# A change to a kernel

A Trainium2 kernel in raw Bass. Each change is traced through the code before it is run; then its result is given, and at the end why.

## The inputs

From the reference program:

~~~python
kernel_name = 'mk_prb_d1_jaxref_r8_9fe5c6'
~~~

The reference program's inputs, by name, type and shape:

~~~text
L0_attn_x: float32 [32, 256, 128]
L0_attn_Wq: float32 [128, 128]
L0_attn_bq: float32 [128]
L0_attn_Wk: float32 [128, 128]
L0_attn_bk: float32 [128]
L0_attn_Wv: float32 [128, 128]
L0_attn_bv: float32 [128]
L0_attn_Wo: float32 [128, 128]
L0_attn_bo: float32 [128]
L0_attn_Wt: float32 [128, 1]
L0_attn_bt: float32 [1]
L0_attn_Wg: float32 [128, 128]
L0_attn_bg: float32 [128]
L0_ffn_weight: float32 [128, 128]
~~~

## The kernel

This version passes the check below.

~~~python
from contextlib import ExitStack
import concourse.bass as bass
from concourse import mybir
P = 128
F32 = mybir.dt.float32
BF16 = mybir.dt.bfloat16
ALU = mybir.AluOpType
ACT = mybir.ActivationFunctionType
AX = mybir.AxisListType
B, S, D = 32, 256, 128
H, DH = 16, 8
KEEP = S // 4
T = S // P
PARTS = 3
STACK = PARTS * PARTS * DH
EPS_LN = 1e-5
NORM_FLOOR = 1e-12
Q_SCALE = 0.25
REMOVED = -4.0
IS_REMOVED = -2.0
N_DMA_STACK = 2 * PARTS * PARTS
def build(nc, x, Wq, bq, Wk, bk, Wv, bv, Wo, bo, Wt, bt, Wg, bg, Wf, out):
    ctx = ExitStack()
    with ctx:
        def sb(name, shape, dt=F32):
            return ctx.enter_context(nc.sbuf_tensor(name, shape, dt))
        def psum(name):
            return ctx.enter_context(nc.psum_tensor(name, [P, 512], F32))
        def sem(name):
            return ctx.enter_context(nc.semaphore(name))
        ident = sb("ident", [P, P])
        w_all = sb("w_all", [P, 4 * D])
        w_ffn_raw = sb("w_ffn_raw", [P, D])
        w_ffn_sign = sb("w_ffn_sign", [P, D])
        w_ffn = sb("w_ffn", [P, D])
        w_o = sb("w_o", [P, D])
        wt_col = sb("wt_col", [P, 1])
        wt_wide = sb("wt_wide", [P, P])
        bias_all = sb("bias_all", [P, 4 * D])
        bias_o = sb("bias_o", [P, T, D])
        bias_t = sb("bias_t", [P, 1])
        ones_col = sb("ones_col", [P, 1])
        neg_half = sb("neg_half", [P, 4 * H])
        x_in = sb("x_in", [P, T, D])
        bn = sb("bn", [P, T, 6])
        mv = sb("mv", [P, T, 2])
        var_eps = sb("var_eps", [P, T])
        rstd0 = sb("rstd0", [P, T])
        rstd_t = sb("rstd_t", [P, T])
        rstd = sb("rstd", [P, T])
        xn = sb("xn", [P, T, D])
        xnT = sb("xnT", [P, S])
        xsum = sb("xsum", [P, 1])
        qkvg = sb("qkvg", [P, T, 4 * D])
        v_ext = sb("v_ext", [P, T, H, DH + 1])
        sq = sb("sq", [P, T, 2 * D])
        norm2 = sb("norm2", [P, T * 2 * H])
        inv0 = sb("inv0", [P, T * 2 * H])
        inv_t = sb("inv_t", [P, T * 2 * H])
        inv = sb("inv", [P, T * 2 * H])
        qkn = sb("qkn", [P, T, 2 * D])
        rest = sb("rest", [P, 2 * S])
        parts = sb("parts", [P, PARTS, 2 * S], BF16)
        q_stack = sb("q_stack", [STACK, H * S], BF16)
        k_stack = sb("k_stack", [STACK, H * S], BF16)
        gate_e = sb("gate_e", [P, T, D])
        gate = sb("gate", [P, T, D])
        temp_w = sb("temp_w", [P, 6])
        exp_scale = sb("exp_scale", [P, 1])
        work = sb("work", [P, T, S])
        top8 = sb("top8", [P, T, 8])
        expd = sb("expd", [P, T, S])
        probs = sb("probs", [P, T, S])
        probsT = sb("probsT", [P, T, S])
        copied_mark = sb("copied_mark", [P, 1])
        rden = sb("rden", [P, T])
        attn = sb("attn", [P, T, D])
        attnT = sb("attnT", [P, S])
        mix = sb("mix", [P, T, D])
        base = sb("base", [P, T, D])
        res = sb("res", [P, T, D])
        p_tr = psum("p_tr")
        p_proj = [psum(f"p_proj{t}") for t in range(T)]
        p_score = [psum(f"p_score{t}") for t in range(T)]
        p_prT = [psum(f"p_prT{t}") for t in range(T)]
        p_small = psum("p_small")
        s_const = sem("s_const")
        s_ident0 = sem("s_ident0")
        s_ident = sem("s_ident")
        s_setup = sem("s_setup")
        s_wfT = sem("s_wfT")
        s_wsign = sem("s_wsign")
        s_x = sem("s_x")
        s_var = sem("s_var")
        s_rstd0 = sem("s_rstd0")
        s_xn = sem("s_xn")
        s_xT = sem("s_xT")
        s_xnT = sem("s_xnT")
        s_xsum = sem("s_xsum")
        s_proj = sem("s_proj")
        s_z = sem("s_z")
        s_qkvg = sem("s_qkvg")
        s_vext = sem("s_vext")
        s_sq = sem("s_sq")
        s_norm2 = sem("s_norm2")
        s_inv0 = sem("s_inv0")
        s_qkn = sem("s_qkn")
        s_qkT = sem("s_qkT")
        s_rest = sem("s_rest")
        s_parts = sem("s_parts")
        s_pchain = sem("s_pchain")
        s_stack = sem("s_stack")
        s_gexp = sem("s_gexp")
        s_tz = sem("s_tz")
        s_texp = sem("s_texp")
        s_escale = sem("s_escale")
        s_fchain = sem("s_fchain")
        s_score = sem("s_score")
        s_copied = sem("s_copied")
        s_exp = sem("s_exp")
        s_hchain = sem("s_hchain")
        s_probs = sem("s_probs")
        s_prT = sem("s_prT")
        s_prTc = sem("s_prTc")
        s_av = sem("s_av")
        s_attn = sem("s_attn")
        s_aT = sem("s_aT")
        s_aTc = sem("s_aTc")
        s_y = sem("s_y")
        s_bchain = sem("s_bchain")
        s_res = sem("s_res")
        s_out = sem("s_out")
        x_v = x.rearrange("b (t p) d -> b p t d", p=P)
        out_v = out.rearrange("b (t p) d -> b p t d", p=P)
        N_CONST = 14
        def chain(eng, semaphore):
            eng.sem_clear(semaphore)
            count = [0]
            def link(ins):
                count[0] += 1
                ins.then_inc(semaphore, 1)
                eng.wait_ge(semaphore, count[0])
            return link
        block = ctx.enter_context(nc.Block())
        @block.sync
        def _(sp):
            for i, w in enumerate((Wq, Wk, Wv, Wg)):
                sp.dma_start(w_all[:, i * D:(i + 1) * D], w).then_inc(s_const, 16)
            for i, v in enumerate((bq, bk, bv, bg)):
                sp.dma_start(bias_all[:, i * D:(i + 1) * D],
                             v.rearrange("(a d) -> a d", a=1).broadcast_to([P, D])).then_inc(s_const, 16)
            for t in range(T):
                sp.dma_start(bias_o[:, t, :], bo.rearrange("(a d) -> a d", a=1).broadcast_to([P, D])).then_inc(s_const, 16)
            sp.dma_start(bias_t[:, :], bt.rearrange("(a d) -> a d", a=1).broadcast_to([P, 1])).then_inc(s_const, 16)
            sp.dma_start(w_o[:, :], Wo).then_inc(s_const, 16)
            sp.dma_start(w_ffn_raw[:, :], Wf).then_inc(s_const, 16)
            sp.dma_start(wt_col[:, :], Wt).then_inc(s_const, 16)
            with sp.Fori(0, B) as b:
                sp.wait_ge(s_res, b)
                sp.dma_start(x_in[:, :, :], x_v[b]).then_inc(s_x, 16)
                sp.wait_ge(s_parts, b + 1)
                for i in range(PARTS):
                    for j in range(PARTS):
                        r0 = (i * PARTS + j) * DH
                        for dst, part, c0 in ((q_stack, i, 0), (k_stack, j, S)):
                            sp.dma_start(dst[r0:r0 + DH, :].rearrange("d (h s) -> d h s", h=H),
                                         parts[:, part, c0:c0 + S]).then_inc(s_stack, 16)
                sp.wait_ge(s_res, b + 1)
                sp.dma_start(out_v[b], res[:, :, :]).then_inc(s_out, 16)
            sp.wait_ge(s_out, 16 * B)
        @block.gpsimd
        def _(pool):
            pool.memset(ident[:, :], 0.0).then_inc(s_ident0, 1)
            pool.wait_ge(s_ident0, 1)
            pool.affine_select(out=ident[:, :], in_=ident[:, :], compare_op=ALU.not_equal, fill=1.0, base=0,
                               pattern=[[-1, P]], channel_multiplier=1).then_inc(s_ident, 1)
            pool.memset(neg_half[:, :], -0.5).then_inc(s_ident, 1)
            pool.memset(ones_col[:, :], 1.0).then_inc(s_ident, 1)
            pool.memset(v_ext[:, :, :, DH:DH + 1], 1.0).then_inc(s_ident, 1)
            pool.wait_ge(s_ident, 4)
            with pool.Fori(0, B) as n:
                link = chain(pool, s_pchain)
                pool.wait_ge(s_var, n + 1)
                pool.tensor_tensor(rstd0[:, :], var_eps[:, :], neg_half[:, 0:T], ALU.pow).then_inc(s_rstd0, 1)
                pool.wait_ge(s_qkvg, 2 * n + 2)
                pool.tensor_tensor(sq[:, :, :], qkvg[:, :, 0:2 * D], qkvg[:, :, 0:2 * D], ALU.mult).then_inc(s_sq, 1)
                pool.wait_ge(s_norm2, n + 1)
                pool.tensor_tensor(inv0[:, :], norm2[:, :], neg_half[:, :], ALU.pow).then_inc(s_inv0, 1)
                pool.wait_ge(s_rest, 2 * n + 2)
                pool.wait_ge(s_stack, 16 * N_DMA_STACK * n)
                for i in range(PARTS - 1):
                    link(pool.tensor_tensor(parts[:, i, :], rest[:, :], ones_col[:, 0:1].broadcast_to([P, 2 * S]), ALU.mult))
                    link(pool.tensor_tensor(rest[:, :], rest[:, :], parts[:, i, :], ALU.subtract))
                pool.tensor_copy(parts[:, PARTS - 1, :], rest[:, :]).then_inc(s_parts, 1)
        @block.tensor
        def _(pe):
            pe.wait_ge(s_const, 16 * N_CONST)
            pe.wait_ge(s_ident, 4)
            pe.transpose(p_tr[:, 0:P], w_ffn_raw[:, :], ident[:, :]).then_inc(s_wfT, 1)
            pe.wait_ge(s_setup, 2)
            with pe.Fori(0, B) as n:
                pe.wait_ge(s_xn, n + 1)
                for t in range(T):
                    mm = pe.transpose(p_tr[:, t * P:(t + 1) * P], xn[:, t, :], ident[:, :])
                mm.then_inc(s_xT, 1)
                pe.wait_ge(s_xnT, n + 1)
                for t in range(T):
                    pe.matmul(p_proj[t][:, :], xnT[:, t * P:(t + 1) * P], w_all[:, :], start=True, stop=True).then_inc(s_proj, 1)
                pe.wait_ge(s_xsum, n + 1)
                pe.matmul(p_small[:, 32:33], wt_wide[:, :], xsum[:, :], start=True, stop=True).then_inc(s_z, 1)
                pe.wait_ge(s_qkn, 2 * n + 2)
                for c in range(2):
                    for t in range(T):
                        mm = pe.transpose(p_tr[:, (c * T + t) * P:(c * T + t + 1) * P], qkn[:, t, c * D:(c + 1) * D], ident[:, :])
                mm.then_inc(s_qkT, 1)
                with pe.Fori(0, H) as h:
                    g = n * H + h
                    pe.wait_ge(s_stack, 16 * N_DMA_STACK * (n + 1))
                    for t in range(T):
                        pe.wait_ge(s_probs, 2 * g + t)
                        pe.wait_ge(s_exp, 2 * g + t)
                        pe.matmul(p_score[t][:, 0:S], q_stack[:, bass.ds(h * S + t * P, P)], k_stack[:, bass.ds(h * S, S)],
                                  start=True, stop=True).then_inc(s_score, 1)
                    for t in range(T):
                        pe.wait_ge(s_probs, 2 * g + t + 1)
                        for j in range(T):
                            mm = pe.transpose(p_prT[t][:, j * P:(j + 1) * P], probs[:, t, j * P:(j + 1) * P], ident[:, :])
                        mm.then_inc(s_prT, 1)
                    for t in range(T):
                        pe.wait_ge(s_prTc, 2 * g + t + 1)
                        pe.wait_ge(s_attn, 2 * g + t)
                        for j in range(T):
                            mm = pe.matmul(p_small[:, 16 * t:16 * t + DH + 1], probsT[:, t, j * P:(j + 1) * P],
                                           v_ext[:, j, bass.ds(h, 1), :], start=(j == 0), stop=(j == T - 1))
                        mm.then_inc(s_av, 1)
                pe.wait_ge(s_attn, 2 * H * (n + 1))
                for t in range(T):
                    mm = pe.transpose(p_tr[:, t * P:(t + 1) * P], attn[:, t, :], ident[:, :])
                mm.then_inc(s_aT, 1)
                for t in range(T):
                    pe.matmul(p_proj[1][:, t * P:(t + 1) * P], xnT[:, t * P:(t + 1) * P], w_ffn[:, :], start=True, stop=True)
                pe.wait_ge(s_aTc, n + 1)
                for t in range(T):
                    mm = pe.matmul(p_proj[0][:, t * P:(t + 1) * P], attnT[:, t * P:(t + 1) * P], w_o[:, :], start=True, stop=True)
                mm.then_inc(s_y, 1)
        @block.scalar
        def _(act):
            act.wait_ge(s_wfT, 1)
            act.activation(w_ffn_sign[:, :], p_tr[:, 0:P], ACT.Sign).then_inc(s_wsign, 1)
            with act.Fori(0, B) as n:
                act.wait_ge(s_xT, n + 1)
                act.copy(xnT[:, :], p_tr[:, 0:S]).then_inc(s_xnT, 1)
                act.wait_ge(s_qkvg, 2 * n + 2)
                act.activation(gate_e[:, :, :], qkvg[:, :, 3 * D:4 * D], ACT.Exp, scale=-1.0).then_inc(s_gexp, 1)
                act.copy(v_ext[:, :, :, 0:DH], qkvg[:, :, 2 * D:3 * D].rearrange("p t (h d) -> p t h d", h=H)).then_inc(s_vext, 1)
                act.wait_ge(s_tz, n + 1)
                act.activation(temp_w[:, 1:2], temp_w[:, 0:1], ACT.Exp, scale=-1.0).then_inc(s_texp, 1)
                act.wait_ge(s_qkT, n + 1)
                act.mul(rest[:, 0:S], p_tr[:, 0:S], Q_SCALE).then_inc(s_rest, 1)
                act.copy(rest[:, S:2 * S], p_tr[:, S:2 * S]).then_inc(s_rest, 1)
                act.wait_ge(s_escale, n + 1)
                with act.Fori(0, H) as h:
                    g = n * H + h
                    for t in range(T):
                        act.wait_ge(s_copied, 2 * g + t + 1)
                        act.wait_ge(s_probs, 2 * g + t)
                        act.activation(expd[:, t, :], p_score[t][:, 0:S], ACT.Exp, scale=exp_scale[:, 0:1]).then_inc(s_exp, 1)
                    for t in range(T):
                        act.wait_ge(s_prT, 2 * g + t + 1)
                        act.copy(probsT[:, t, :], p_prT[t][:, 0:S]).then_inc(s_prTc, 1)
                act.wait_ge(s_aT, n + 1)
                act.copy(attnT[:, :], p_tr[:, 0:S]).then_inc(s_aTc, 1)
        @block.vector
        def _(dve):
            dve.wait_ge(s_const, 16 * N_CONST)
            dve.wait_ge(s_wsign, 1)
            dve.wait_ge(s_ident, 4)
            dve.tensor_tensor(w_ffn[:, :], w_ffn_sign[:, :], ident[:, :], ALU.add).then_inc(s_setup, 1)
            dve.tensor_copy(wt_wide[:, :], wt_col[:, 0:1].broadcast_to([P, P])).then_inc(s_setup, 1)
            with dve.Fori(0, B) as n:
                link = chain(dve, s_fchain)
                dve.wait_ge(s_x, 16 * n + 16)
                for t in range(T):
                    link(dve.bn_stats(bn[:, t, :], x_in[:, t, :]))
                for t in range(T):
                    link(dve.bn_aggr(mv[:, t, :], bn[:, t, :]))
                dve.tensor_scalar(var_eps[:, :], mv[:, :, 1], EPS_LN, None, ALU.add).then_inc(s_var, 1)
                dve.wait_ge(s_rstd0, n + 1)
                dve.wait_ge(s_var, n + 1)
                link(dve.tensor_tensor(rstd_t[:, :], rstd0[:, :], rstd0[:, :], ALU.mult))
                link(dve.tensor_tensor(rstd_t[:, :], rstd_t[:, :], var_eps[:, :], ALU.mult))
                link(dve.tensor_scalar(rstd_t[:, :], rstd_t[:, :], -0.5, 1.5, ALU.mult, ALU.add))
                link(dve.tensor_tensor(rstd[:, :], rstd_t[:, :], rstd0[:, :], ALU.mult))
                for t in range(T):
                    ins = dve.tensor_scalar(xn[:, t, :], x_in[:, t, :], mv[:, t, 0:1], rstd[:, t:t + 1], ALU.subtract, ALU.mult)
                    if t == 0:
                        link(ins)
                ins.then_inc(s_xn, 1)
                dve.wait_ge(s_xnT, n + 1)
                dve.tensor_reduce(xsum[:, :], xnT[:, :], AX.X, ALU.add).then_inc(s_xsum, 1)
                for t in range(T):
                    dve.wait_ge(s_proj, 2 * n + t + 1)
                    dve.tensor_tensor(qkvg[:, t, :], p_proj[t][:, :], bias_all[:, :], ALU.add).then_inc(s_qkvg, 1)
                dve.wait_ge(s_z, n + 1)
                dve.tensor_scalar(temp_w[:, 0:1], p_small[:, 32:33], 1.0 / S, bias_t[:, 0:1], ALU.mult, ALU.add).then_inc(s_tz, 1)
                dve.wait_ge(s_sq, n + 1)
                link(dve.tensor_reduce(norm2[:, :], sq[:, :, :].rearrange("p t (c d) -> p (t c) d", d=DH), AX.X, ALU.add))
                dve.tensor_scalar(norm2[:, :], norm2[:, :], NORM_FLOOR ** 2, None, ALU.max).then_inc(s_norm2, 1)
                dve.wait_ge(s_texp, n + 1)
                link(dve.tensor_scalar(temp_w[:, 2:3], temp_w[:, 1:2], 1.0, None, ALU.add))
                link(dve.reciprocal(temp_w[:, 3:4], temp_w[:, 2:3]))
                link(dve.tensor_scalar(temp_w[:, 4:5], temp_w[:, 3:4], 0.5, Q_SCALE, ALU.add, ALU.mult))
                dve.reciprocal(exp_scale[:, :], temp_w[:, 4:5]).then_inc(s_escale, 1)
                dve.wait_ge(s_inv0, n + 1)
                dve.wait_ge(s_norm2, n + 1)
                link(dve.tensor_tensor(inv_t[:, :], inv0[:, :], inv0[:, :], ALU.mult))
                link(dve.tensor_tensor(inv_t[:, :], inv_t[:, :], norm2[:, :], ALU.mult))
                link(dve.tensor_scalar(inv_t[:, :], inv_t[:, :], -0.5, 1.5, ALU.mult, ALU.add))
                link(dve.tensor_tensor(inv[:, :], inv_t[:, :], inv0[:, :], ALU.mult))
                dve.wait_ge(s_qkvg, 2 * n + 2)
                for t in range(T):
                    dve.tensor_tensor(qkn[:, t, :].rearrange("p (c d h) -> p c h d", c=2, d=DH),
                                      qkvg[:, t, 0:2 * D].rearrange("p (c h d) -> p c h d", c=2, d=DH),
                                      inv[:, t * 2 * H:(t + 1) * 2 * H].rearrange("p (c h a) -> p c h a", c=2, a=1).broadcast_to([P, 2, H, DH]),
                                      ALU.mult).then_inc(s_qkn, 1)
                dve.wait_ge(s_gexp, n + 1)
                link(dve.tensor_scalar(gate_e[:, :, :], gate_e[:, :, :], 1.0, None, ALU.add))
                link(dve.reciprocal(gate[:, :, :], gate_e[:, :, :]))
                with dve.Fori(0, H) as h:
                    g = n * H + h
                    hlink = chain(dve, s_hchain)
                    for t in range(T):
                        dve.wait_ge(s_score, 2 * g + t + 1)
                        hlink(dve.tensor_copy(work[:, t, :], p_score[t][:, 0:S]))
                        dve.memset(copied_mark[:, :], 0.0).then_inc(s_copied, 1)
                        for r in range(KEEP // 8):
                            hlink(dve.max(top8[:, t, :], work[:, t, :]))
                            hlink(dve.match_replace(work[:, t, :], top8[:, t, :], work[:, t, :], REMOVED))
                        dve.wait_ge(s_exp, 2 * g + t + 1)
                        dve.wait_ge(s_prT, 2 * g + t)
                        dve.scalar_tensor_tensor(out=probs[:, t, :], in0=work[:, t, :], scalar=IS_REMOVED, in1=expd[:, t, :],
                                                 op0=ALU.is_lt, op1=ALU.mult).then_inc(s_probs, 1)
                    for t in range(T):
                        dve.wait_ge(s_av, 2 * g + t + 1)
                        o = p_small[:, 16 * t:16 * t + DH + 1]
                        hlink(dve.reciprocal(rden[:, t:t + 1], o[:, DH:DH + 1]))
                        dve.tensor_scalar(attn[:, t, bass.ds(h * DH, DH)], o[:, 0:DH], rden[:, t:t + 1], None,
                                          ALU.mult).then_inc(s_attn, 1)
                blink = chain(dve, s_bchain)
                dve.wait_ge(s_y, n + 1)
                link3 = p_proj[0][:, 0:S].rearrange("p (t d) -> p t d", t=T)
                blink(dve.tensor_tensor(mix[:, :, :], link3, xn[:, :, :], ALU.subtract))
                blink(dve.tensor_tensor(mix[:, :, :], mix[:, :, :], bias_o[:, :, :], ALU.add))
                blink(dve.tensor_tensor(mix[:, :, :], mix[:, :, :], gate[:, :, :], ALU.mult))
                blink(dve.tensor_tensor(base[:, :, :], p_proj[1][:, 0:S].rearrange("p (t d) -> p t d", t=T), x_in[:, :, :], ALU.add))
                dve.wait_ge(s_out, 16 * n)
                dve.tensor_tensor(res[:, :, :], base[:, :, :], mix[:, :, :], ALU.add).then_inc(s_res, 1)
_INS = ["L0_attn_x", "L0_attn_Wq", "L0_attn_bq", "L0_attn_Wk", "L0_attn_bk", "L0_attn_Wv", "L0_attn_bv", "L0_attn_Wo",
        "L0_attn_bo", "L0_attn_Wt", "L0_attn_bt", "L0_attn_Wg", "L0_attn_bg", "L0_ffn_weight"]
def kernel(**inputs):
    import numpy as _np
    import concourse.bacc as _bacc
    from concourse import mybir as _mybir
    from concourse.bass_utils import run_bass_kernel_spmd as _run
    nc = _bacc.Bacc("TRN2", target_bir_lowering=False, num_devices=1)
    arrays, args = {}, []
    for name in _INS:
        a = _np.ascontiguousarray(inputs[name])
        arrays[f"in_{name}"] = a
        args.append(nc.dram_tensor(f"in_{name}", a.shape, _mybir.dt.from_np(a.dtype), kind="ExternalInput").ap())
    args.append(nc.dram_tensor("out_0", (B, S, D), _mybir.dt.float32, kind="ExternalOutput").ap())
    build(nc, *args)
    r = _run(nc, [arrays], core_ids=[0])
    return r.results[0]["out_0"]
~~~

## The check

Each version is built for the chip and then run in the instruction-level simulator with its race detector on. The run must end, and the outputs must be finite and agree with the reference within bounds. A version can fail by a data race, a semaphore race, a deadlock, NaN or inf, wrong values, a read of memory that it has not written, or a refusal by the build. The simulator fills memory that was never written with NaN and refuses most reads of bytes that still belong to an earlier tile. The race detector takes semaphore waits and drains, with what follows from them, as order. Queue order serves between TensorE's matmuls and transposes, except in the row-tile case below; on another engine it does not order a compute instruction's write after an earlier compute instruction's read, whatever the distance. It also counts as data races, when nothing orders them, two engines on one PSUM bank and 32-partition quadrant, reads included; two matmuls from different row tiles of one tiling mode into one bank and quadrant; and two Pool instructions in which different Q7 cores both read or both write the same 16 partitions, the cores being counted from each operand's start partition. A wait on an engine's compute instruction covers its earlier compute instructions. Most reads of SBUF or PSUM bytes last written under another tensor's name are refused, padding included.

## Change 1, to the kernel above

~~~diff
--- before.py
+++ after.py
@@ -117,6 +117,7 @@
         s_fchain = sem("s_fchain")
         s_score = sem("s_score")
         s_copied = sem("s_copied")
+        s_round = [sem(f"s_round{t}") for t in range(T)]
         s_exp = sem("s_exp")
         s_hchain = sem("s_hchain")
         s_probs = sem("s_probs")
@@ -217,8 +218,8 @@
                     g = n * H + h
                     pe.wait_ge(s_stack, 16 * N_DMA_STACK * (n + 1))
                     for t in range(T):
-                        pe.wait_ge(s_probs, 2 * g + t)
-                        pe.wait_ge(s_exp, 2 * g + t)
+                        pe.wait_ge(s_probs, 2 * g)
+                        pe.wait_ge(s_exp, 2 * g)
                         pe.matmul(p_score[t][:, 0:S], q_stack[:, bass.ds(h * S + t * P, P)], k_stack[:, bass.ds(h * S, S)],
                                   start=True, stop=True).then_inc(s_score, 1)
                     for t in range(T):
@@ -262,7 +263,7 @@
                 with act.Fori(0, H) as h:
                     g = n * H + h
                     for t in range(T):
-                        act.wait_ge(s_copied, 2 * g + t + 1)
+                        act.wait_ge(s_copied, g + 1)
                         act.wait_ge(s_probs, 2 * g + t)
                         act.activation(expd[:, t, :], p_score[t][:, 0:S], ACT.Exp, scale=exp_scale[:, 0:1]).then_inc(s_exp, 1)
                     for t in range(T):
@@ -330,12 +331,20 @@
                     g = n * H + h
                     hlink = chain(dve, s_hchain)
                     for t in range(T):
+                        dve.sem_clear(s_round[t])
+                    for t in range(T):
                         dve.wait_ge(s_score, 2 * g + t + 1)
-                        hlink(dve.tensor_copy(work[:, t, :], p_score[t][:, 0:S]))
-                        dve.memset(copied_mark[:, :], 0.0).then_inc(s_copied, 1)
-                        for r in range(KEEP // 8):
-                            hlink(dve.max(top8[:, t, :], work[:, t, :]))
-                            hlink(dve.match_replace(work[:, t, :], top8[:, t, :], work[:, t, :], REMOVED))
+                        dve.tensor_copy(work[:, t, :], p_score[t][:, 0:S]).then_inc(s_round[t], 1)
+                    dve.memset(copied_mark[:, :], 0.0).then_inc(s_copied, 1)
+                    for r in range(KEEP // 8):
+                        for t in range(T):
+                            dve.wait_ge(s_round[t], 2 * r + 1)
+                            dve.max(top8[:, t, :], work[:, t, :]).then_inc(s_round[t], 1)
+                        for t in range(T):
+                            dve.wait_ge(s_round[t], 2 * r + 2)
+                            dve.match_replace(work[:, t, :], top8[:, t, :], work[:, t, :], REMOVED).then_inc(s_round[t], 1)
+                    for t in range(T):
+                        dve.wait_ge(s_round[t], KEEP // 4 + 1)
                         dve.wait_ge(s_exp, 2 * g + t + 1)
                         dve.wait_ge(s_prT, 2 * g + t)
                         dve.scalar_tensor_tensor(out=probs[:, t, :], in0=work[:, t, :], scalar=IS_REMOVED, in1=expd[:, t, :],
~~~

### Trace

**Step 1, the hunks.**
- Hunk 1 adds two semaphores, `s_round[0]` and `s_round[1]`.
- Hunk 2 lowers PE's waits before the score matmul into `p_score[t]` from `2 * g + t` to `2 * g`, on `s_probs` and `s_exp`.
- Hunk 3 changes ACT's wait before the exponential from `s_copied >= 2 * g + t + 1` to `g + 1`.
- Hunk 4 rewrites DVE's head body: it clears `s_round[t]`, does both copies into `work`, one memset of `copied_mark` with one `s_copied` increment, then eight rounds interleaved over t on `top8` and `work`, then a wait of `KEEP // 4 + 1` before `probs`. `hlink` no longer covers these instructions.

**Step 2, new names and room.** The kernel's semaphores number around fifty, and the Trainium skill's overview gives 256 per NeuronCore. No SBUF or PSUM tensor is added. `s_round` is a list built at the same level as `s_score`, so DVE's body sees it. Operands keep their shapes, engines and memories, and all start at partition 0, so the Vector hazard of two inputs in different quadrants does not arise.

**Step 3, PE's weaker waits.** Can PE overwrite `p_score[1]` while something still reads the previous head's scores? The readers are DVE's `tensor_copy` and ACT's exponential.
- g = 0: both waits are for 0, and no earlier reader exists.
- g = 1: PE waits `s_exp >= 2`. ACT increments once per t, so 2 means both exponentials of g = 0 are done. `s_probs >= 2` means both `probs` writes are done, and the copies of head 0 precede those on DVE.
- g = 255 (n = 15, h = 15): the waits are for 510, which is 255 heads times two.

The old extra `+ t` at t = 1 asked for t = 0 of the current head, which never touches bank `p_score[1]`. PE may now write `p_score[1]` while DVE copies `p_score[0]`; each PSUM tensor is `[P, 512]` F32, one whole 2 KiB bank, so the banks differ. The two score matmuls have the same 72 contraction rows from partition 0, so there are no different row tiles.

**Step 4, DVE's copies and the mark.** For t the copy waits `s_score >= 2 * g + t + 1`: 1 and 2 at g = 0, 201 and 202 at g = 100. PE increments in t order, so each copy follows its own matmul. The memset then increments `s_copied` to g + 1.

The copies are no longer waited for before the memset. Does `s_copied >= g + 1` still prove that both reads of PSUM ended? ACT's wait is on a later instruction of the same engine, and the check states that a wait on an engine's compute instruction covers its earlier compute instructions. Both copies come before the memset on DVE, so ACT's read of bank `p_score[0]` or `p_score[1]` is ordered after DVE's.

At the new count, g = 0 needs 1, g = 100 needs 101, g = 255 needs 256. With one increment per head, head g's memset is exactly number g + 1, so the value cannot be met a head early.

**Step 5, the memset against itself.** Two memsets write `copied_mark` in successive heads. Between them DVE waits on `s_round` values from `max` instructions that come after the first memset, which covers it. Nobody reads the bytes.

**Step 6, the round counts.** KEEP is 64, so there are 8 rounds. On `s_round[t]`:
- copy: 1.
- r = 0: `max` waits 1 and brings 2; `match_replace` waits 2 and brings 3.
- r = 4: `max` waits 9 and brings 10; `match_replace` waits 10 and brings 11.
- r = 7: `max` waits 15 and brings 16; `match_replace` waits 16 and brings 17.

The final wait is 64 // 4 + 1 = 17, which agrees. Every instruction on slot t waits for its predecessor's completion on that slot, so `work` read after write, `top8` read after write, and the overwrite of `top8` after `match_replace` read it are all ordered. The other t uses disjoint columns of `work` and `top8`, and its own semaphore. The in-place `match_replace` is as it was, and each row still loses its 64 largest in eight groups, so the values do not move.

**Step 7, the clears.** Can `sem_clear(s_round[t])` meet an increment still in flight or a pending wait? Before the clear at head g + 1, DVE itself has passed the wait for 17, which is all the increments of head g. All waits on these semaphores are in DVE's own stream, ahead of the clear. Each value is reached by one chain of increments only, since each link waits for the one before. At the first head the semaphores start at 0. The semaphore side holds.

**Step 8, what the removed `hlink` calls used to order.** `hlink` now wraps only the two reciprocals, with waits 1 and 2 after the clear in `chain`; both are met before the next clear.

`work[:, t, :]` is rewritten at head g + 1 while `probs` of head g read it. The wait after a reciprocal covers the earlier `scalar_tensor_tensor`, and PE's score for g + 1 additionally needed `s_probs >= 2 * g + 2`. `rden[:, 1:2]` is read by the last `attn` product and rewritten one head later, with the `s_round` waits of the new head between them, on later DVE instructions. These orders survive.

**Step 9, `expd`, `probs`, and a possible cycle.** ACT writes `expd[:, t, :]` after `s_probs >= 2 * g + t`; the previous head's reader of slot t is number 2g + t - 1, so it is covered. `probs[:, t, :]` waits `s_prT >= 2 * g + t`, beyond the previous transpose of that slot.

For a deadlock, follow head 0: both scores issue with no wait on this head, the two copies and the mark run, ACT does t = 0 at `s_copied` 1. The rounds need only DVE. `probs` t = 0 needs `s_exp` 1; ACT's t = 1 then needs `s_probs` 1. PE transposes t = 0 on `s_probs` 1 and gives `s_prT` 1, which `probs` t = 1 needs along with `s_exp` 2. ACT copies `probsT` after that, PE multiplies, DVE divides, `s_attn` reaches 2. No wait looks back on itself, and h = 15 runs the same way into `s_aT`.

**Step 10, weighing.** No fault was met. The riskiest new access is ACT's exponential of `p_score[t]` after copies that no wait of their own confirms; it rests on the memset's `.then_inc(s_copied, 1)` coming after both copies on DVE, together with `act.wait_ge(s_copied, g + 1)`. The forecast is that the version passes.

Verdict before the run: it passes the check (chance of passing: 94 in 100).

### Result

The version passed the check.

## Why change 1 passed

A near version deadlocked:

~~~text
DeadlockException: Deadlock detected!
simulate(): machine quiescent with 18 timeline(s) still parked — deadlock:
  core 0 I-123: parked on SemWait { wait: SyncWait { sync_type: semaphore, id: 107, ant_name: Some("s_var"), wait_mode: sem_ge_reg, wait_value: None, wait_reg: Some("Pool_tmp_120") }, receive_overhead_ns: 35 }
  core 0 I-205: parked on SemWait { wait: SyncWait { sync_type: semaphore, id: 137, ant_name: Some("s_probs"), wait_mode: sem_ge_reg, wait_value: None, wait_reg: Some("PE_tmp_202") }, receive_overhead_ns: 12 }
[cut]
~~~

From that version to this one:

~~~diff
--- before.py
+++ after.py
@@ -219,6 +219,6 @@
                     pe.wait_ge(s_stack, 16 * N_DMA_STACK * (n + 1))
                     for t in range(T):
-                        pe.wait_ge(s_probs, 2 * g + t)
-                        pe.wait_ge(s_exp, 2 * g + t)
+                        pe.wait_ge(s_probs, 2 * g)
+                        pe.wait_ge(s_exp, 2 * g)
                         pe.matmul(p_score[t][:, 0:S], q_stack[:, bass.ds(h * S + t * P, P)], k_stack[:, bass.ds(h * S, S)],
                                   start=True, stop=True).then_inc(s_score, 1)
~~~

The version holds because `pe.wait_ge(s_probs, 2 * g)` and `pe.wait_ge(s_exp, 2 * g)` ask only for earlier heads. DVE now takes both `p_score[t]` copies, waiting up to `s_score` 2g + 2, before its single `s_copied` increment. ACT's exponential needs `s_copied` at g + 1, and `probs` needs that exponential. So both scores must be issued before anything of the current head can raise `s_exp` or `s_probs`.

The near version kept `2 * g + t`. At g = 0, t = 1, PE waits for `s_probs` 1. That needs `s_exp` 1, which needs `s_copied` 1, which needs the copy waiting for `s_score` 2, which is PE's held matmul. The message shows I-205 parked on `s_probs` with a `PE_tmp_202` register, which fits this wait. I-123, parked on `s_var`, is likely Pool at its next image, a consequence. The cycle follows from the code.

The lower waits still protect the banks: 2g of each counter means that both exponentials and both `probs` of every earlier head are done, and their copies came earlier on DVE. ACT's read after DVE's copies rests on the later memset, by the check's rule that a wait on an engine's compute instruction covers its earlier compute instructions.

On a chip. No chip run of this version is shown, and a pass in the simulator leaves that open.

The trace in hindsight. The forecast was right. Step 9 decided it, with "both scores issue with no wait on this head", and step 3 closed the bank reuse. Step 3 noted that the old `+ t` asked for the current head's t = 0, but did not say that keeping it would deadlock under the new DVE order; the near run shows that. Recounted: 2g is 510 at g = 255; rounds end at 17; STACK is 72; the `s_copied` need is g + 1; 46 semaphores become 48. The pass settles, for the checker, the memset standing for both copies and the `s_round` clears.

To carry over. When a change makes one engine consume both tiles before it signals either, check that the producer of the second tile does not wait for a result that depends on that signal from the first.
